# A change to a kernel

A Trainium2 kernel in raw Bass. Each change is traced through the code before it is run; then its result is given, and at the end why.

## The inputs

The reference program's inputs, by name, type and shape:

~~~text
L0_attn_a_x: float32 [4, 2048, 256]
L0_attn_a_W: float32 [256, 256]
L0_attn_a_b: float32 [256]
L0_attn_b_Wq: float32 [1024, 256]
L0_attn_b_bq: float32 [1024]
L0_attn_b_Wk: float32 [1024, 256]
L0_attn_b_bk: float32 [1024]
L0_attn_b_Wv: float32 [1024, 256]
L0_attn_b_bv: float32 [1024]
L0_attn_b_Wo: float32 [256, 1024]
L0_attn_b_bo: float32 [256]
L0_ffn_W_r: float32 [256, 256]
L0_ffn_W_k: float32 [256, 256]
L0_ffn_W_v: float32 [256, 256]
L0_ffn_mu_r: float32 [256]
L0_ffn_mu_k: float32 [256]
~~~

## The kernel

This version passes the check below. Parts that the changes do not touch are left out, as marked.

~~~python
from contextlib import ExitStack
import concourse.bass as bass
import numpy as np
from concourse import mybir
F32 = mybir.dt.float32
F32R = mybir.dt.float32r
F16 = mybir.dt.float16
ALU = mybir.AluOpType
ACT = mybir.ActivationFunctionType
AX = mybir.AxisListType
P = 128
BATCH, SEQ, C = 4, 2048, 256
NBLK = BATCH * SEQ // P
BPB = SEQ // P
CK = C // P
EPS = 1e-5
HEADS, HD = 16, 64
QKV = HEADS * HD
# ... lines 19 to 23 left out
class Need:
    def __init__(self, eng):
        self.eng = eng
    def __call__(self, sem, count):
        if not isinstance(count, int) or count > 0:
            self.eng.wait_ge(sem, count)
def identity(nc, pool, tile, made, n=1):
    nc.gpsimd.memset(tile[:, :], 0.0).then_inc(made, 1)
# ... lines 32 to 38 stand in the diff
    CPB = CHUNKS // BATCH
    SLOTS = 4
    R, K = 0, 1
    HIGH, LOW = 0, 1
    TERMS = ((HIGH, HIGH), (LOW, HIGH), (HIGH, LOW))
    def sem(what):
        return sems.enter_context(nc.semaphore(f"{name}_{what}"))
    with ExitStack() as mem:
        def sb(what, shape, dt=F32):
            return mem.enter_context(nc.sbuf_tensor(f"{name}_{what}", shape, dt))
        def bank(what):
            return mem.enter_context(nc.psum_tensor(f"{name}_{what}", [P, 2, 512], F32))
# ... lines 51 to 55 left out
        mv = sb("mv", [P, CB, 2])
        veps = sb("veps", [P, CB])
        rstd = sb("rstd", [P, CB])
        power = sb("power", [P, CB])
        one = sb("one", [P, CB])
        eps = sb("eps", [P, CB])
# ... lines 62 to 68 left out
        relu = sb("relu", [P, CK, N])
        act = sb("act", [P, CK, N])
        act_h = sb("act_h", [P, CK, N], F32R)
# ... lines 72 to 82 stand in the diff
        r_ps = bank("r_ps")
        v_ps = bank("v_ps")
        load = [sem(f"load{s}") for s in range(2)]
        stored = [sem(f"stored{s}") for s in range(2)]
        consts = sem("consts")
        ident_made = sem("ident_made")
        w_high = sem("w_high")
        w_low = sem("w_low")
        valued = sem("valued")
        stats_made = sem("stats_made")
        mv_made = sem("mv_made")
        veps_made = sem("veps_made")
        rstd_made = sem("rstd_made")
        xn_made = sem("xn_made")
# ... lines 97 to 112 left out
        if value is not None:
            value_wt, value_b = value
            wa = sb("wa", [P, CK, C])
            ba = sb("ba", [P, C])
# ... lines 117 to 144 left out
        def _(sp):
            need = Need(sp)
            if value is not None:
                for b in range(BATCH):
                    sp.dma_start(xn[:, b, :], x_in[1, b * BPB, :].partition_broadcast(P)).then_inc(value_in, 16)
            def fetch(c, s):
                sp.dma_start(x_raw[:, s % 2, :, :], chunk(x_in, c)).then_inc(load[s % 2], 16)
# ... lines 152 to 156 left out
            def store(c, s):
                sp.dma_start(chunk(x_out, c), x_new[:, s % 2, :, :]).then_inc(stored[s % 2], 16)
# ... lines 159 to 173 left out
        def _(pool):
            need = Need(pool)
            nc.gpsimd.memset(power[:, :], -0.5).then_inc(ident_made, 1)
# ... lines 177 to 183 stand in the diff
                nc.gpsimd.tensor_tensor(rstd[:, :], veps[:, :], power[:, :], ALU.pow).then_inc(made, 1)
            first = 1 if value is not None else 0
            if value is not None:
                pool.wait_ge(va_mv, 1)
                inverse_std(1, va_rstd)
            def next_value(b):
                if value is not None:
                    nc.gpsimd.tensor_copy(value_now[:, :], vb[:, b, :]).then_inc(value_now_made, 1)
            def take(b, slot, loads):
                pool.wait_ge(load[slot % 2], 16 * loads)
                if value is None:
# ... lines 195 to 200 left out
                nc.gpsimd.tensor_tensor(x[:, slot, :, :], x_raw[:, slot % 2, :, :], row,
                                        ALU.add).then_inc(valued, 1)
            def std_of(c):
                pool.wait_ge(mv_made, c + 1)
                need(xn_made, c)
                inverse_std(c + 1 + first, rstd_made)
            def step_of(c, s):
                pool.wait_ge(xt_made, c + 1)
                need(mix_made, 2 * c)
                nc.gpsimd.tensor_tensor(step[:, :, :], xt[:, s % 2, :, 1:N + 1], xt[:, s % 2, :, 0:N],
                                        ALU.subtract).then_inc(step_made, 1)
# ... lines 212 to 220 left out
            def add_gated(c, s):
# ... lines 222 to 224 left out
                nc.gpsimd.tensor_tensor(flat(x_new[:, s % 2, :, :]), flat(x[:, s % SLOTS, :, :]),
                                        flat(gated[:, :, :]), ALU.add).then_inc(x_made, 1)
# ... lines 227 to 246 left out
        def _(dve):
            need = Need(dve)
            def moments(src, n, made):
                for j in range(CB):
                    last = nc.vector.bn_stats(stats[:, j, :], src[:, j, :])
                last.then_inc(stats_made, 1)
                dve.wait_ge(stats_made, n)
                nc.vector.memset(carrier[:, :], 0.0)
                for j in range(CB):
                    last = nc.vector.bn_aggr(mv[:, j, :], stats[:, j, :])
                last.then_inc(made, 1)
            def normalize(src, made):
                for j in range(CB):
                    last = nc.vector.tensor_scalar(xn[:, j, :], src[:, j, :], mv[:, j, 0:1], rstd[:, j:j + 1],
                                                   ALU.subtract, ALU.mult)
                last.then_inc(made, 1)
            first = 1 if value is not None else 0
            if value is not None:
                dve.wait_ge(value_in, 16 * BATCH)
# ... lines 266 to 275 stand in the diff
                    nc.vector.tensor_tensor(vb[:, b, :], v_ps[:, b // 2, (b % 2) * C:(b % 2 + 1) * C],
                                            ba[:, :], ALU.add).then_inc(vb_made, 1)
            def moments_of(c, slot):
                dve.wait_ge(valued, c + 1)
                need(rstd_made, c)
                need(xn_made, c)
                moments(x[:, slot, :, :], c + 1 + first, mv_made)
            def normalize_of(c, slot):
                dve.wait_ge(rstd_made, c + 1)
                need(t_done, c)
                if value is not None:
                    dve.wait_ge(va_t, BATCH)
                normalize(x[:, slot, :, :], xn_made)
            def mix_of(c, s):
                dve.wait_ge(step_made, c + 1)
                for n, m in enumerate((K, R)):
# ... lines 292 to 298 left out
            def mix_low(c, n):
# ... lines 300 to 302 left out
                nc.vector.tensor_tensor(mix_l[:, m, :, :], mix[:, m, :, :], mix_h[:, m, :, :].bitcast(F32),
                                        ALU.subtract).then_inc(mixl_made, 1)
# ... lines 305 to 311 left out
            def act_low(c):
                for m in range(CK):
                    dve.wait_ge(acth_made, CK * c + m + 1)
                    need(v_done, 2 * c)
                    nc.vector.tensor_tensor(act_l[:, m, :], act[:, m, :], act_h[:, m, :].bitcast(F32),
                                            ALU.subtract).then_inc(actl_made, 1)
# ... lines 318 to 343 left out
        def _(act_e):
            need = Need(act_e)
# ... lines 346 to 357 stand in the diff
                    nc.scalar.activation(mix[:, b // 2, :, (b % 2) * P:(b % 2 + 1) * P],
                                         t_ps[:, :, b * P:(b + 1) * P], ACT.Copy).then_inc(va_xt, 1)
            def transposed(c, s):
                act_e.wait_ge(t_done, c + 1)
# ... lines 362 to 368 stand in the diff
                nc.scalar.activation(xt[:, s % 2, :, 0:1], before, ACT.Copy)
                nc.scalar.activation(xt[:, s % 2, :, 1:N + 1], t_ps[:, :, :], ACT.Copy).then_inc(xt_made, 1)
            def mix_high(c, n):
                m = (K, R)[n]
                act_e.wait_ge(mix_made, 2 * c + n + 1)
                need((k_done, r_done)[n], 2 * c)
                nc.scalar.activation(mix_h[:, m, :, :], mix[:, m, :, :], ACT.Copy).then_inc(mixh_made, 1)
            def act_high(c, m):
                act_e.wait_ge(act_made, CK * c + m + 1)
                need(v_done, 2 * c)
                nc.scalar.activation(act_h[:, m, :], act[:, m, :], ACT.Copy).then_inc(acth_made, 1)
# ... lines 380 to 382 left out
            def batch(act_e, b):
                for s in range(CPB):
# ... lines 385 to 387 left out
                    for m in range(CK):
                        act_e.wait_ge(k_done, CK * c + m + 1)
                        need(act_made, CK * (c - 1) + m + 1)
                        nc.scalar.activation(relu[:, m, :], k_ps[:, m, :], ACT.Relu).then_inc(relu_made, 1)
                    for m in range(CK):
                        act_e.wait_ge(relu_made, CK * c + m + 1)
# ... lines 394 to 402 left out
                    for h in range(2):
                        act_e.wait_ge(r_done, 2 * c + h + 1)
                        need(gated_made, 2 * (c - 1) + h + 1)
                        nc.scalar.activation(gate[:, h, :], r_ps[:, h, :], ACT.Sigmoid).then_inc(gate_made, 1)
            over_batches(batch)(act_e)
        @block.tensor
# ... lines 409 to 415 stand in the diff
                    for k in range(CK):
                        last = nc.tensor.transpose(t_ps[:, k, b * P:(b + 1) * P],
                                                   xn[:, b, k * P:(k + 1) * P], ident[:, :])
# ... lines 419 to 428 left out
            def transposes(c):
                pe.wait_ge(xn_made, c + 1)
                need(xt_made, c)
                for k in range(CK):
                    for j in range(CB):
                        last = nc.tensor.transpose(t_ps[:, k, j * P:(j + 1) * P],
# ... lines 435 to 441 stand in the diff
                    need(gated_made, 2 * (c - 1) + h + 1)
                    if value is not None and isinstance(c, int) and c == 0:
                        pe.wait_ge(vb_made, BATCH)
                    for j in range(2):
                        t = (2 * h + j) * P
                        for n, (wp, xp) in enumerate(TERMS):
                            for k in range(CK):
                                last = nc.tensor.matmul(
                                    v_ps[:, h, j * C:(j + 1) * C],
                                    (act_h, act_l)[xp][:, k, t:t + P], w_parts[wp][:, WV, k, :],
# ... lines 452 to 484 left out
def attention_phase(nc, sems, x_in, x_out, wq_t, wk_t, wv, wo_t, bq, bk, bv, bo, cos, sin, sin_neg):
    AHEAD = 2
    WCOLS = 8
# ... lines 488 to 490 left out
    QC, KC, VC = 0, QKV, 2 * QKV
    def sem(what):
        return sems.enter_context(nc.semaphore(f"at_{what}"))
    with ExitStack() as mem:
        def sb(what, shape, dt=F32):
            return mem.enter_context(nc.sbuf_tensor(f"at_{what}", shape, dt))
        def pb(what, shape):
            return mem.enter_context(nc.psum_tensor(f"at_{what}", shape, F32))
        w_h = sb("w_h", [P, CK, 3 * QKV], F32R)
        w_l = sb("w_l", [P, CK, 3 * QKV], F32R)
        wo_h = sb("wo_h", [P, WCOLS, C], F32R)
        wo_l = sb("wo_l", [P, WCOLS, C], F32R)
        raw = sb("raw", [P, 2, CK * QKV])
        cos_sb = sb("cos", [P, BPB, HD // 2])
        sin_sb = sb("sin", [P, BPB, HD // 2])
# ... lines 506 to 512 stand in the diff
        v_up = sb("v_up", [P, WCOLS])
        masks = sb("masks", [P, 3, 2 * P])
        mask_even = sb("mask_even", [P, 2 * P])
        ident = sb("ident", [P, P])
# ... lines 517 to 519 left out
        mv = sb("mv", [P, 2])
        veps = sb("veps", [P, 1])
        power = sb("power", [P, 1])
        eps = sb("eps", [P, 1])
        carrier = sb("carrier", [P, 2])
        pool_carrier = sb("pool_carrier", [P, 1])
        rstd = sb("rstd", [P, 1])
# ... lines 527 to 532 left out
        k_rope = sb("k_rope", [P, 2, 512])
        q_rope = sb("q_rope", [P, 2, 512])
        qt_h = sb("qt_h", [P, WCOLS, P], F32R)
        qt_l = sb("qt_l", [P, WCOLS, P], F32R)
        kt_h = sb("kt_h", [P, WCOLS, 2, P], F32R)
        kt_l = sb("kt_l", [P, WCOLS, 2, P], F32R)
        v_h = sb("v_h", [P, 2, HEADS, VE], F16)
        v_l = sb("v_l", [P, 2, HEADS, HD], F16)
        masked = sb("masked", [P, 2, GROUP, 2 * P])
# ... lines 542 to 551 stand in the diff
        pr_ps = pb("pr_ps", [P, 2, 512])
        c_ps = pb("c_ps", [P, 512])
        tb = [pb(f"tb{n}", [P, 512]) for n in range(3)]
        tab_in = sem("tab_in")
        raw_in = [sem("raw_in0"), sem("raw_in1")]
        made = sem("made")
        w_high = sem("w_high")
        w_low = sem("w_low")
        w_free = sem("w_free")
        v_bound = sem("v_bound")
        v_chain = sem("v_chain")
        v_scaled = sem("v_scaled")
        wo_scaled = sem("wo_scaled")
        bv_made = sem("bv_made")
        ob_done = sem("ob_done")
        out_bias_made = sem("out_bias_made")
        res_biased = sem("res_biased")
        wt_done = sem("wt_done")
        wt_high = sem("wt_high")
        wt_low = sem("wt_low")
# ... lines 572 to 575 left out
        mv_made = sem("mv_made")
        veps_made = sem("veps_made")
        rstd_made = sem("rstd_made")
        xn_made = sem("xn_made")
        tx_done = sem("tx_done")
        xt_high = sem("xt_high")
        xt_low = sem("xt_low")
        k_done = sem("k_done")
        q_done = sem("q_done")
        k_copied = sem("k_copied")
# ... lines 586 to 590 left out
        k_roped = sem("k_roped")
        q_roped = sem("q_roped")
        tk_done = sem("tk_done")
        tq_done = sem("tq_done")
        kt_high = sem("kt_high")
        kt_low = sem("kt_low")
# ... lines 597 to 630 left out
        def wait_turn(pe, what, n, i):
            at = TURNS.index((what, n)) - 3
            step = i
            while True:
                if at < 0:
                    at, step = at + len(TURNS), step - 1
                if isinstance(step, int) and step < 0:
                    pe.wait_ge(qt_low, 2)
                    pe.wait_ge(xt_low, AHEAD)
# ... lines 640 to 646 left out
        MADE = 3 + 6 + 5 + 1
# ... lines 648 to 658 left out
        def _(sp):
            need = Need(sp)
            for s in range(AHEAD):
                sp.dma_start(x_ln[:, s, :], x_in[:, s, :]).then_inc(ln_in[s], 16)
            def weights(n, ap):
# ... lines 664 to 671 left out
            for dst, src in tables:
                sp.dma_start(dst, src).then_inc(tab_in, 16)
            weights(2, wv)
            weights(3, wo_t)
            def pair(sp, j):
                for s in range(2):
                    i = 2 * j + s
                    if exists(j, s + AHEAD):
                        sp.wait_ge(xn_made, i + 1)
                        sp.dma_start(x_ln[:, s, :], x_in[:, i + AHEAD, :]).then_inc(ln_in[s], 16)
                    need(stored[s], count(j, s) - 16)
                    sp.dma_start(x_res[:, s, :], x_in[:, i, :]).then_inc(res_in[s], 16)
                    if exists(j, s - 1):
                        sp.wait_ge(x_made, i)
                        sp.dma_start(x_out[:, i - 1, :], x_res[:, 1 - s, :]).then_inc(stored[1 - s], 16)
            over_pairs(pair)(sp)
            sp.wait_ge(x_made, NBLK)
            sp.dma_start(x_out[:, NBLK - 1, :], x_res[:, 1, :]).then_inc(stored[1], 16)
            for s in range(2):
                sp.wait_ge(stored[s], 16 * NBLK // 2)
# ... lines 692 to 701 stand in the diff
            for m, half, kind in ((0, 0, own), (1, 0, own), (1, 1, past), (2, 0, past), (2, 1, own)):
                part = masks[:, m, half * P:(half + 1) * P]
                nc.gpsimd.affine_select(out=part, in_=part, **kind).then_inc(made, 1)
            nc.gpsimd.memset(kt_h[:, :, 1, :].bitcast(F32), 0.0).then_inc(made, 1)
            nc.gpsimd.memset(kt_l[:, :, 1, :].bitcast(F32), 0.0).then_inc(made, 1)
            nc.gpsimd.memset(v_h[:, 1, :, 0:HD], 0.0).then_inc(made, 1)
            nc.gpsimd.memset(v_h[:, :, :, HD:VE], 1.0).then_inc(made, 1)
# ... lines 709 to 720 stand in the diff
                nth = 4 * f + 2 * is_q + ch + 1
                if not is_q:
                    pool.wait_ge(k_copied, 2 * f + ch + 1)
                    nc.gpsimd.tensor_tensor(proj[:, ch, :], proj[:, ch, :],
                                            bias[:, QKV + ch * 512:QKV + ch * 512 + 512], ALU.add).then_inc(k_biased, 1)
                pool.wait_ge(biased_by, 2 * f + ch + 1)
                nc.gpsimd.tensor_tensor(pool_carrier[:, :], eps[:, :], eps[:, :], ALU.add)
# ... lines 728 to 731 left out
                pool.wait_ge(by, 2 * f + ch + 1)
                need(transposed, 2 * (f - 1) + ch + 1)
                nc.gpsimd.tensor_tensor(rope_sb[:, ch, :], by_cos[:, ch, :], by_sin[:, ch, :],
# ... lines 735 to 742 stand in the diff
            for ch in range(2):
                rope(0, ch, 0, queries)
            for ch in range(2):
                rope(1, ch, 1, keys)
            def pair(pool, j):
                for s in range(2):
                    i = 2 * j + s
                    if exists(j, s + 2):
                        inverse_std(i + 2)
                    pool.wait_ge(res_in[s], count(j, s))
                    pool.wait_ge(out_bias_made, 1)
                    nc.gpsimd.tensor_tensor(x_res[:, s, :], x_res[:, s, :], out_bias[:, :],
                                            ALU.add).then_inc(res_biased, 1)
# ... lines 756 to 763 left out
        def _(dve):
            need = Need(dve)
            def moments(t, slot, loaded):
                dve.wait_ge(ln_in[slot], loaded)
                nc.vector.bn_stats(stats[:, :], x_ln[:, slot, :]).then_inc(stats_made, 1)
                dve.wait_ge(stats_made, t + 1)
                need(rstd_made, t)
                nc.vector.memset(carrier[:, 0:1], 0.0)
                nc.vector.bn_aggr(mv[:, :], stats[:, :]).then_inc(mv_made, 1)
            def normalize(t, slot):
                dve.wait_ge(rstd_made, t + 1)
                need(tx_done, t)
                nc.vector.tensor_scalar(xn[:, :], x_ln[:, slot, :], mv[:, 0:1], rstd[:, :],
                                        ALU.subtract, ALU.mult).then_inc(xn_made, 1)
            def low(out, src, high, sem_, dt=F32):
                high = high.bitcast(F32) if dt is F32 else high
                nc.vector.tensor_tensor(out, src, high, ALU.subtract).then_inc(sem_, 1)
            def xt_low_of(t, slot, bank):
                dve.wait_ge(xt_high, t + 1)
                low(xt_l[:, slot, :, :], bank[:, 0:C].rearrange("p (k t) -> p k t", k=CK),
                    xt_h[:, slot, :, :], xt_low)
# ... lines 785 to 791 left out
                last.then_inc(by, 1)
            def key_sines(f, ch, n):
                sines(f, ch, n, k_biased, k_by)
# ... lines 795 to 800 stand in the diff
                                        ALU.add).then_inc(q_biased, 1)
            def kt_low_of(f, b, slot, bank):
                dve.wait_ge(kt_high, 2 * f + b + 1)
                low(kt_l[:, 4 * b:4 * b + 4, slot, :], bank[:, :].rearrange("p (k t) -> p k t", k=4),
                    kt_h[:, 4 * b:4 * b + 4, slot, :], kt_low)
            def qt_low_of(f, b, bank):
# ... lines 807 to 823 stand in the diff
                                    apply_absolute_value=True).then_inc(v_chain, 1)
            dve.wait_ge(v_chain, 1)
            nc.vector.tensor_scalar(v_down[:, :], wsum[:, :], float(np.sqrt(C)) / V_TOP, 1e-30, ALU.mult,
# ... lines 827 to 864 stand in the diff
                need(p_made, NG * bi + g - 1)
                nc.vector.memset(carrier[:, 1:2], 0.0)
                for h in range(GROUP):
                    last = nc.vector.tensor_tensor_reduce(
                        out=masked[:, g % 2, h, :], in0=s_ps[:, h % 2, (h // 2) * 2 * P:(h // 2 + 1) * 2 * P],
                        in1=masks[:, 2, :] if odd else mask_even[:, :], scale=1.0, scalar=-3e38,
                        op0=ALU.add, op1=ALU.max, accum_out=top[:, g % 2, h:h + 1])
                last.then_inc(top_made, 1)
                dve.wait_ge(top_made, NG * bi + g + 1)
                nc.vector.tensor_scalar(shift[:, g % 2, :], top[:, g % 2, :], -SCALE, None,
                                        ALU.mult).then_inc(shift_made, 1)
            def ct_low_of(bi, b):
# ... lines 877 to 883 stand in the diff
                    front, ahead = exists(j, s + 1), exists(j, s + 2)
                    def context(bi, g):
                        dve.wait_ge(pv_done, NG * bi + g + 1)
                        src = c_ps[:, 0:GROUP * VE].rearrange("p (h d) -> p h d", d=VE)
                        nc.vector.reciprocal(inv[:, :, :], src[:, :, HD:VE]).then_inc(inv_made, 1)
                        dve.wait_ge(inv_made, NG * bi + g + 1)
                        nc.vector.tensor_tensor(
                            ctx[:, g * GROUP * HD:(g + 1) * GROUP * HD].rearrange("p (h d) -> p h d", d=HD),
                            src[:, :, 0:HD], inv[:, :, :].broadcast_to([P, GROUP, HD]),
                            ALU.mult).then_inc(ctx_made, 1)
                    def pt_low_of(g):
                        for half in range(2):
                            n = 2 * g + half
                            dve.wait_ge(pt_high, 2 * NG * i + n + 1)
                            low(pt_l[:, g % 2, half, :], turn_bank("pt", n)[:, :], pt_h[:, g % 2, half, :],
                                pt_low, F16)
                    tops(i, s, 1)
                    if ahead:
                        moments(i + 2, s, count(j, s + 2))
# ... lines 903 to 906 left out
                    for ch in range(2):
                        dve.wait_ge(v_high, 2 * i + ch + 1)
                        nc.vector.tensor_tensor(v_l[:, s, 8 * ch:8 * ch + 8, :],
                                                pr_ps[:, ch, :].rearrange("p (h d) -> p h d", d=HD),
                                                v_h[:, s, 8 * ch:8 * ch + 8, 0:HD], ALU.subtract).then_inc(v_low, 1)
# ... lines 912 to 928 left out
                    if exists(j, s - 1):
                        dve.wait_ge(wo_done, i)
                        dve.wait_ge(res_biased, i)
                        nc.vector.tensor_tensor(x_res[:, 1 - s, :], c_ps[:, 0:C], x_res[:, 1 - s, :],
                                                ALU.add).then_inc(x_made, 1)
# ... lines 934 to 964 left out
            nc.vector.tensor_tensor(x_res[:, 1, :], c_ps[:, 0:C], x_res[:, 1, :], ALU.add).then_inc(x_made, 1)
        @block.scalar
        def _(act):
            def copy(out, in_, sem_):
                nc.scalar.activation(out, in_, ACT.Copy).then_inc(sem_, 1)
            def xt_high_of(t, slot, bank):
                act.wait_ge(tx_done, t + 1)
                copy(xt_h[:, slot, :, :], bank[:, 0:C].rearrange("p (k t) -> p k t", k=CK), xt_high)
            def kt_high_of(f, b, slot, bank):
                act.wait_ge(tk_done, 2 * f + b + 1)
                copy(kt_h[:, 4 * b:4 * b + 4, slot, :], bank[:, :].rearrange("p (k t) -> p k t", k=4), kt_high)
            def qt_high_of(f, b, bank):
                act.wait_ge(tq_done, 2 * f + b + 1)
                copy(qt_h[:, 4 * b:4 * b + 4, :], bank[:, :].rearrange("p (k t) -> p k t", k=4), qt_high)
            def keys_copy(f, ch):
# ... lines 980 to 1004 stand in the diff
                for h in range(GROUP):
                    last = nc.scalar.activation(prob[:, g % 2, h, :], masked[:, g % 2, h, :], ACT.Exp,
# ... lines 1007 to 1009 left out
            def pair(act, j):
                for s in range(2):
                    i = 2 * j + s
                    front, ahead = exists(j, s + 1), exists(j, s + 2)
                    def pt_high_of(g):
                        for half in range(2):
                            n = 2 * g + half
                            act.wait_ge(pt_done, 2 * NG * i + n + 1)
                            copy(pt_h[:, g % 2, half, :], turn_bank("pt", n)[:, :], pt_high)
                    exps(i, 1)
                    for ch in range(2):
                        act.wait_ge(vp_done, 2 * i + ch + 1)
                        Need(act)(pv_done, NG * i if exists(j, s - 1) else 0)
                        copy(v_h[:, s, 8 * ch:8 * ch + 8, 0:HD],
# ... lines 1024 to 1055 left out
        def _(pe):
# ... lines 1057 to 1060 left out
            def transpose_x(t, bank):
                pe.wait_ge(xn_made, t + 1)
# ... lines 1063 to 1065 left out
            def project(slot, ch, col, done):
                for n, (xp, wp) in enumerate(TERMS):
                    for k in range(CK):
                        last = nc.tensor.matmul(pr_ps[:, ch, :], xt[xp][:, slot, k, :], w[wp][:, k, col:col + 512],
# ... lines 1070 to 1072 left out
            def key(f, ch, slot):
                need(q_biased, 2 * (f - 1) + ch + 1)
                project(slot, ch, KC + ch * 512, k_done)
            def query(ch, slot, read, read_count):
                pe.wait_ge(read, read_count + ch + 1)
                project(slot, ch, QC + ch * 512, q_done)
            def transpose_context(b, bank):
                for a in range(4):
                    last = nc.tensor.transpose(bank[:, a * P:(a + 1) * P],
                                               ctx[:, (4 * b + a) * P:(4 * b + a + 1) * P], ident[:, :])
                last.then_inc(tc_done, 1)
            def transpose_rope(f, b, src, roped, bank, done):
                pe.wait_ge(roped, 2 * f + b + 1)
                for a in range(4):
                    last = nc.tensor.transpose(bank[:, a * P:(a + 1) * P], src[:, b, a * P:(a + 1) * P], ident[:, :])
# ... lines 1088 to 1093 stand in the diff
                                                start=n == 0 and a == 0, stop=n == 2 and a == WCOLS - 1)
                last.then_inc(wo_done, 1)
            def values_product(g):
# ... lines 1097 to 1103 left out
                        nc.tensor.matmul(out[:, 0:HD], ph, v_l[:, slot, head, :], start=False, stop=False)
                        last = nc.tensor.matmul(out, pl, v_h[:, slot, head, :], start=False, stop=slot == 1)
                last.then_inc(pv_done, 1)
# ... lines 1107 to 1142 stand in the diff
                need(top_made, NG * bi + g)
                for a in range(2):
                    for n, (qp, kp) in enumerate(TERMS):
                        for e in range(2):
                            rows = slice(e * HD, (e + 1) * HD)
                            last = nc.tensor.matmul(
                                s_ps[:, e, a * 2 * P:(a + 1) * 2 * P],
                                (qt_h, qt_l)[qp][rows, 2 * g + a, :],
                                (kt_h, kt_l)[kp][rows, 2 * g + a, :, :].rearrange("p s t -> p (s t)"),
# ... lines 1152 to 1159 stand in the diff
                    front, ahead = exists(j, s + 1), exists(j, s + 2)
                    def transpose_prob(g):
                        pe.wait_ge(p_made, NG * i + g + 1)
                        for half in range(2):
                            wait_turn(pe, "pt", 2 * g + half, i)
                            bank = turn_bank("pt", 2 * g + half)
                            for a in range(4):
                                h, slot = 2 * half + a // 2, a % 2
                                last = nc.tensor.transpose(bank[:, a * P:(a + 1) * P],
                                                           prob[:, g % 2, h, slot * P:(slot + 1) * P], ident[:, :])
                            last.then_inc(pt_done, 1)
                    scores(i, 1)
                    for ch in range(2):
                        if front:
                            pe.wait_ge(k_copied, 2 * (i + 1) + ch + 1)
                        else:
                            pe.wait_ge(q_biased, 2 * i + ch + 1)
                        project(s, ch, VC + ch * 512, vp_done)
# ... lines 1178 to 1216 left out
                    for ch in range(2):
                        if front and ch == 1:
                            wait_turn(pe, "tq", 1, i)
                            transpose_rope(i + 1, 1, q_rope, q_roped, turn_bank("tq", 1), tq_done)
                        if ahead:
                            pe.wait_ge(xt_low, i + 3)
                            key(i + 2, ch, s)
# ... lines 1224 to 1235 left out
            output(NBLK - 1)
def build(nc, x, wa_t, ba, wq_t, bq, wk_t, bk, wv, bv, wo_t, bo, wr_t, wkk_t, wvv_t, mu_r, mu_k, cos, sin, sin_neg,
          out):
# ... lines 1239 to 1247 stand in the diff
    lay = lambda a: np.ascontiguousarray(a.astype(np.float32).reshape(BPB, P, HD // 2).transpose(1, 0, 2))
    return lay(np.cos(angle)), lay(np.sin(angle)), lay(-np.sin(angle))
def kernel(**inputs):
# ... lines 1251 to 1255 left out
    a = {name: _np.asarray(value) for name, value in inputs.items()}
    cos, sin, sin_neg = rope_tables()
    arrays = {
        "x": lay(a["L0_attn_a_x"].reshape(NBLK, P, C).transpose(1, 0, 2)),
        "wa_t": lay(a["L0_attn_a_W"].T), "ba": lay(a["L0_attn_a_b"]),
        "wq_t": lay(a["L0_attn_b_Wq"].T), "bq": lay(a["L0_attn_b_bq"]),
        "wk_t": lay(a["L0_attn_b_Wk"].T), "bk": lay(a["L0_attn_b_bk"]),
        "wv": lay(a["L0_attn_b_Wv"]), "bv": lay(a["L0_attn_b_bv"].reshape(QKV // P, P).T),
        "wo_t": lay(a["L0_attn_b_Wo"].T), "bo": lay(a["L0_attn_b_bo"]),
        "wr_t": lay(a["L0_ffn_W_r"].T), "wkk_t": lay(a["L0_ffn_W_k"].T), "wvv_t": lay(a["L0_ffn_W_v"].T),
        "mu_r": lay(a["L0_ffn_mu_r"].reshape(CK, P).T), "mu_k": lay(a["L0_ffn_mu_k"].reshape(CK, P).T),
# ... lines 1267 to 1276 left out
~~~

## The check

Each version is built for the chip and then run in the instruction-level simulator with its race detector on. The run must end, and the outputs must be finite and agree with the reference within bounds. A version can fail by a data race, a semaphore race, a deadlock, NaN or inf, wrong values, a read of memory that it has not written, or a refusal by the build. The simulator fills memory that was never written with NaN and refuses most reads of bytes that still belong to an earlier tile.

## Change 1, to the kernel above

~~~diff
--- before.py
+++ after.py
@@ -32,7 +32,11 @@
     pool.wait_ge(made, n)
     nc.gpsimd.affine_select(out=tile[:, :], in_=tile[:, :], compare_op=ALU.not_equal, fill=1.0,
                             base=0, pattern=[[-1, P]], channel_multiplier=1).then_inc(made, 1)
-def ffn_phase(nc, sems, name, x_in, x_out, wr_t, wk_t, wv_t, mu_r, mu_k, value=None):
+def ffn_constants(nc, stack):
+    def sb(what, shape, dt=F32):
+        return stack.enter_context(nc.sbuf_tensor(f"ffn_{what}", shape, dt))
+    return (sb("w_h", [P, 3, CK, C], F32R), sb("w_l", [P, 3, CK, C], F32R), sb("mu", [P, 2, CK]), sb("ident", [P, P]))
+def ffn_phase(nc, sems, name, x_in, x_out, tiles, weights=None, value=None):
     CB = 4
     N = CB * P
     CHUNKS = NBLK // CB
@@ -72,11 +76,9 @@
         act_l = sb("act_l", [P, CK, N], F32R)
         gate = sb("gate", [P, 2, 2 * C])
         gated = sb("gated", [P, 2, 2 * C])
-        w_raw = sb("w_raw", [P, 3, CK, C])
-        w_h = sb("w_h", [P, 3, CK, C], F32R)
-        w_l = sb("w_l", [P, 3, CK, C], F32R)
-        mu = sb("mu", [P, 2, CK])
-        ident = sb("ident", [P, P])
+        if weights is not None:
+            w_raw = sb("w_raw", [P, 3, CK, C])
+        w_h, w_l, mu, ident = tiles
         WR, WK, WV = range(3)
         t_ps = bank("t_ps")
         k_ps = bank("k_ps")
@@ -177,7 +179,9 @@
             nc.gpsimd.memset(eps[:, :], EPS)
             nc.gpsimd.memset(one[:, :], 1.0)
             nc.gpsimd.memset(zero[:, :, :], 0.0).then_inc(ident_made, 1)
-            identity(nc, pool, ident, ident_made, 3)
+            if weights is not None:
+                identity(nc, pool, ident, ident_made, 3)
+            pool.wait_ge(ident_made, 2)
             def inverse_std(n, made):
                 nc.gpsimd.tensor_tensor(veps[:, :], mv[:, :, 1], eps[:, :], ALU.add).then_inc(veps_made, 1)
                 pool.wait_ge(veps_made, n)
@@ -266,10 +270,11 @@
                 moments(xn, 1, va_mv)
                 dve.wait_ge(va_rstd, 1)
                 normalize(xn, va_xn)
-            dve.wait_ge(consts, 16 * 5)
-            dve.wait_ge(w_high, 1)
-            nc.vector.tensor_tensor(w_l[:, :, :, :], w_raw[:, :, :, :], w_h[:, :, :, :].bitcast(F32),
-                                    ALU.subtract).then_inc(w_low, 1)
+            if weights is not None:
+                dve.wait_ge(consts, 16 * 5)
+                dve.wait_ge(w_high, 1)
+                nc.vector.tensor_tensor(w_l[:, :, :, :], w_raw[:, :, :, :], w_h[:, :, :, :].bitcast(F32),
+                                        ALU.subtract).then_inc(w_low, 1)
             if value is not None:
                 for b in range(BATCH):
                     dve.wait_ge(va_done, b + 1)
@@ -346,12 +351,14 @@
             if value is not None:
                 act_e.dma_start(wa[:, :, :], value_wt.rearrange("(k p) c -> p k c", p=P)).then_inc(wa_in, 16)
                 act_e.dma_start(ba[:, :], value_b.partition_broadcast(P)).then_inc(wa_in, 16)
-            for w, ap in ((WR, wr_t), (WK, wk_t), (WV, wv_t)):
-                act_e.dma_start(w_raw[:, w, :, :], ap.rearrange("(k p) c -> p k c", p=P)).then_inc(consts, 16)
-            act_e.dma_start(mu[:, R, :], mu_r).then_inc(consts, 16)
-            act_e.dma_start(mu[:, K, :], mu_k).then_inc(consts, 16)
-            act_e.wait_ge(consts, 16 * 5)
-            nc.scalar.activation(w_h[:, :, :, :], w_raw[:, :, :, :], ACT.Copy).then_inc(w_high, 1)
+            if weights is not None:
+                wr_t, wk_t, wv_t, mu_r, mu_k = weights
+                for w, ap in ((WR, wr_t), (WK, wk_t), (WV, wv_t)):
+                    act_e.dma_start(w_raw[:, w, :, :], ap.rearrange("(k p) c -> p k c", p=P)).then_inc(consts, 16)
+                act_e.dma_start(mu[:, R, :], mu_r).then_inc(consts, 16)
+                act_e.dma_start(mu[:, K, :], mu_k).then_inc(consts, 16)
+                act_e.wait_ge(consts, 16 * 5)
+                nc.scalar.activation(w_h[:, :, :, :], w_raw[:, :, :, :], ACT.Copy).then_inc(w_high, 1)
             if value is not None:
                 act_e.wait_ge(va_t, BATCH)
                 for b in range(BATCH):
@@ -362,7 +369,7 @@
                 need(mix_made, 2 * (c - 1))
                 if s % CPB == 0:
                     before = zero[:, :, :]
-                    act_e.wait_ge(ident_made, 4)
+                    act_e.wait_ge(ident_made, 2)
                 else:
                     before = xt[:, (s - 1) % 2, :, N:N + 1]
                     need(xt_made, c)
@@ -409,7 +416,8 @@
         def _(pe):
             need = Need(pe)
             w_parts = (w_h, w_l)
-            pe.wait_ge(ident_made, 4)
+            if weights is not None:
+                pe.wait_ge(ident_made, 4)
             if value is not None:
                 pe.wait_ge(va_xn, 1)
                 for b in range(BATCH):
@@ -435,7 +443,8 @@
                                                    xn[:, j, k * P:(k + 1) * P], ident[:, :])
                 last.then_inc(t_done, 1)
             transposes(0)
-            pe.wait_ge(w_low, 1)
+            if weights is not None:
+                pe.wait_ge(w_low, 1)
             def values(c):
                 pe.wait_ge(actl_made, CK * (c + 1))
                 for h in range(2):
@@ -506,7 +515,6 @@
         nsin_sb = sb("nsin", [P, BPB, HD // 2])
         bias = sb("bias", [P, 2 * QKV])
         bv_cols = sb("bv_cols", [P, WCOLS])
-        bv_wide = sb("bv_wide", [P, WCOLS, P])
         out_bias = sb("out_bias", [P, C])
         wsum = sb("wsum", [P, WCOLS])
         v_down = sb("v_down", [P, WCOLS])
@@ -542,10 +550,11 @@
         top = sb("top", [P, 2, GROUP])
         shift = sb("shift", [P, 2, GROUP])
         prob = sb("prob", [P, 2, GROUP, 2 * P])
+        bv_wide = prob[:, 0, :, :].rearrange("p a (b c) -> p (a b) c", b=2)
         pt_h = sb("pt_h", [P, 2, 2, 512], F16)
         pt_l = sb("pt_l", [P, 2, 2, 512], F16)
         inv = sb("inv", [P, GROUP, 1])
-        ctx = sb("ctx", [P, QKV])
+        ctx = raw[:, 1, 0:QKV]
         ct_h = sb("ct_h", [P, WCOLS, P], F32R)
         ct_l = sb("ct_l", [P, WCOLS, P], F32R)
         s_ps = pb("s_ps", [P, 2, 512])
@@ -692,10 +701,17 @@
         @block.gpsimd
         def _(pool):
             need = Need(pool)
+            def inverse_std(t):
+                pool.wait_ge(mv_made, t + 1)
+                need(xn_made, t)
+                nc.gpsimd.tensor_tensor(veps[:, :], mv[:, 1:2], eps[:, :], ALU.add).then_inc(veps_made, 1)
+                pool.wait_ge(veps_made, t + 1)
+                nc.gpsimd.tensor_tensor(rstd[:, :], veps[:, :], power[:, :], ALU.pow).then_inc(rstd_made, 1)
             nc.gpsimd.memset(power[:, :], -0.5)
             nc.gpsimd.memset(eps[:, :], EPS)
             nc.gpsimd.memset(masks[:, :, :], 0.0).then_inc(made, 1)
             identity(nc, pool, ident, made, 2)
+            inverse_std(0)
             past = dict(compare_op=ALU.is_ge, fill=MASKED, base=0, pattern=[[1, P]], channel_multiplier=-1)
             own = dict(compare_op=ALU.is_ge, fill=MASKED, base=0, pattern=[[-1, P]], channel_multiplier=1)
             nc.gpsimd.memset(masks[:, 0, P:2 * P], MASKED).then_inc(made, 1)
@@ -709,12 +725,6 @@
             nc.gpsimd.memset(v_l[:, 1, :, :], 0.0).then_inc(made, 1)
             pool.wait_ge(made, MADE - 1)
             nc.gpsimd.tensor_copy(mask_even[:, :], masks[:, 0, :]).then_inc(made, 1)
-            def inverse_std(t):
-                pool.wait_ge(mv_made, t + 1)
-                need(xn_made, t)
-                nc.gpsimd.tensor_tensor(veps[:, :], mv[:, 1:2], eps[:, :], ALU.add).then_inc(veps_made, 1)
-                pool.wait_ge(veps_made, t + 1)
-                nc.gpsimd.tensor_tensor(rstd[:, :], veps[:, :], power[:, :], ALU.pow).then_inc(rstd_made, 1)
             def rope(f, ch, n, kind):
                 biased_by, by, rope_sb, roped, transposed = kind
                 is_q = int(rope_sb is q_rope)
@@ -735,8 +745,7 @@
                                         ALU.add).then_inc(roped, 1)
             keys = (k_biased, k_by, k_rope, k_roped, tk_done)
             queries = (q_biased, q_by, q_rope, q_roped, tq_done)
-            for t in range(AHEAD):
-                inverse_std(t)
+            inverse_std(1)
             pool.wait_ge(tab_in, 16 * 7)
             for ch in range(2):
                 rope(0, ch, 0, keys)
@@ -795,6 +804,8 @@
             def query_sines(f, ch, n):
                 sines(f, ch, n, q_biased, q_by)
             def query_bias(f, ch):
+                if isinstance(f, int) and f == 0:
+                    dve.wait_ge(tab_in, 16 * 7)
                 dve.wait_ge(q_done, 2 * f + ch + 1)
                 dve.wait_ge(k_roped, 2 * f + ch + 1)
                 nc.vector.tensor_tensor(proj[:, ch, :], pr_ps[:, ch, :], bias[:, ch * 512:ch * 512 + 512],
@@ -807,17 +818,28 @@
                 dve.wait_ge(qt_high, 2 * f + b + 1)
                 low(qt_l[:, 4 * b:4 * b + 4, :], bank[:, :].rearrange("p (k t) -> p k t", k=4),
                     qt_h[:, 4 * b:4 * b + 4, :], qt_low)
-            for n, col in ((0, KC), (1, QC)):
+            def weights_low(n, col):
                 dve.wait_ge(w_high, n + 1)
                 for k in range(CK):
                     last = nc.vector.tensor_tensor(
                         w_l[:, k, col:col + QKV], raw[:, n, k * QKV:(k + 1) * QKV],
                         w_h[:, k, col:col + QKV].bitcast(F32), ALU.subtract)
                 last.then_inc(w_free, 1)
-            for t in range(AHEAD):
-                moments(t, t, 16)
-                normalize(t, t)
-                xt_low_of(t, t, tb[t])
+            def wv_low(n):
+                dve.wait_ge(wt_high, n + 1)
+                k, half = divmod(n, 2)
+                cols = VC + half * 512
+                nc.vector.tensor_tensor(w_l[:, k, cols:cols + 512], (s_ps[:, 0, :], s_ps[:, 1, :])[n % 2],
+                                        w_h[:, k, cols:cols + 512].bitcast(F32), ALU.subtract).then_inc(wt_low, 1)
+            moments(0, 0, 16)
+            normalize(0, 0)
+            moments(1, 1, 16)
+            weights_low(0, KC)
+            xt_low_of(0, 0, tb[0])
+            normalize(1, 1)
+            weights_low(1, QC)
+            xt_low_of(1, 1, tb[1])
+            key_sines(0, 0, 0)
             dve.wait_ge(raw_in[0], 32)
             wv_raw = raw[:, 0, :].rearrange("p (a c) -> p a c", a=WCOLS)
             nc.vector.tensor_reduce(wsum[:, :], wv_raw, AX.X, ALU.add,
@@ -827,38 +849,31 @@
                                     ALU.max).then_inc(v_chain, 1)
             dve.wait_ge(v_chain, 2)
             nc.vector.reciprocal(v_up[:, :], v_down[:, :]).then_inc(v_chain, 1)
+            key_sines(0, 1, 0)
             dve.wait_ge(v_chain, 3)
             for a in range(WCOLS):
                 last = nc.vector.tensor_scalar(wv_raw[:, a, :], wv_raw[:, a, :], v_up[:, a:a + 1], None, ALU.mult)
             last.then_inc(v_scaled, 1)
-            dve.wait_ge(tab_in, 16 * 7)
+            query_bias(0, 0)
+            query_sines(0, 0, 0)
+            kt_low_of(0, 0, 0, tb[0])
+            query_bias(0, 1)
+            query_sines(0, 1, 0)
             nc.vector.tensor_copy(bv_wide[:, :, :], bv_cols[:, :].unsqueeze(2).broadcast_to([P, WCOLS, P]))\
                 .then_inc(bv_made, 1)
+            kt_low_of(0, 1, 0, tb[1])
+            for n in range(2):
+                wv_low(n)
+            qt_low_of(0, 0, tb[2])
             dve.wait_ge(ob_done, 1)
             nc.vector.tensor_tensor(out_bias[:, :], c_ps[:, 0:C], out_bias[:, :], ALU.add).then_inc(out_bias_made, 1)
+            qt_low_of(0, 1, tb[0])
+            for n in range(2, 4):
+                wv_low(n)
             wo_raw = raw[:, 1, :].rearrange("p (a c) -> p a c", a=WCOLS)
             for a in range(WCOLS):
                 last = nc.vector.tensor_scalar(wo_raw[:, a, :], wo_raw[:, a, :], v_down[:, a:a + 1], None, ALU.mult)
             last.then_inc(wo_scaled, 1)
-            dve.wait_ge(w_high, 3)
-            nc.vector.tensor_tensor(wo_l[:, :, :], wo_raw, wo_h[:, :, :].bitcast(F32),
-                                    ALU.subtract).then_inc(w_low, 1)
-            for n in range(4):
-                dve.wait_ge(wt_high, n + 1)
-                k, half = divmod(n, 2)
-                cols = VC + half * 512
-                nc.vector.tensor_tensor(w_l[:, k, cols:cols + 512], (pr_ps[:, 0, :], pr_ps[:, 1, :])[n % 2],
-                                        w_h[:, k, cols:cols + 512].bitcast(F32), ALU.subtract).then_inc(wt_low, 1)
-            dve.wait_ge(made, MADE)
-            for ch in range(2):
-                key_sines(0, ch, 0)
-            for ch in range(2):
-                query_bias(0, ch)
-                query_sines(0, ch, 0)
-            for b in range(2):
-                kt_low_of(0, b, 0, tb[b])
-            for b in range(2):
-                qt_low_of(0, b, tb[(b + 2) % 3])
             key_sines(1, 0, 1)
             def tops(bi, odd, g):
                 dve.wait_ge(s_done, NG * bi + g + 1)
@@ -877,7 +892,12 @@
                 dve.wait_ge(ct_high, 2 * bi + b + 1)
                 low(ct_l[:, 4 * b:4 * b + 4, :], turn_bank("tc", b)[:, :].rearrange("p (k t) -> p k t", k=4),
                     ct_h[:, 4 * b:4 * b + 4, :], ct_low)
+            dve.wait_ge(made, MADE)
             tops(0, False, 0)
+            dve.wait_ge(w_high, 3)
+            nc.vector.tensor_tensor(wo_l[:, :, :], wo_raw, wo_h[:, :, :].bitcast(F32),
+                                    ALU.subtract).then_inc(w_low, 1)
+            dve.wait_ge(w_low, 1)
             def pair(dve, j):
                 for s in range(2):
                     i = 2 * j + s
@@ -980,25 +1000,31 @@
                 act.wait_ge(k_done, 2 * f + ch + 1)
                 Need(act)(q_roped, 2 * (f - 1) + ch + 1)
                 copy(proj[:, ch, :], pr_ps[:, ch, :], k_copied)
-            for n, col in ((0, KC), (1, QC)):
+            def weights_high(n, col):
                 act.wait_ge(raw_in[n], 16)
                 copy(w_h[:, :, col:col + QKV], raw[:, n, :].rearrange("p (k c) -> p k c", k=CK), w_high)
-            for t in range(AHEAD):
-                xt_high_of(t, t, tb[t])
-            act.wait_ge(wo_scaled, 1)
-            copy(wo_h[:, :, :], raw[:, 1, :].rearrange("p (a c) -> p a c", a=WCOLS), w_high)
-            for n in range(4):
+            def wv_high(n):
                 act.wait_ge(wt_done, n + 1)
                 k, half = divmod(n, 2)
-                copy(w_h[:, k, VC + half * 512:VC + half * 512 + 512], pr_ps[:, n % 2, :], wt_high)
+                copy(w_h[:, k, VC + half * 512:VC + half * 512 + 512], s_ps[:, n % 2, :], wt_high)
+            weights_high(0, KC)
+            xt_high_of(0, 0, tb[0])
+            weights_high(1, QC)
+            xt_high_of(1, 1, tb[1])
             for ch in range(2):
                 keys_copy(0, ch)
             for b in range(2):
                 kt_high_of(0, b, 0, tb[b])
+            for n in range(2):
+                wv_high(n)
             for b in range(2):
                 qt_high_of(0, b, tb[(b + 2) % 3])
-            for ch in range(2):
-                keys_copy(1, ch)
+            for n in range(2, 4):
+                wv_high(n)
+            keys_copy(1, 0)
+            act.wait_ge(wo_scaled, 1)
+            copy(wo_h[:, :, :], raw[:, 1, :].rearrange("p (a c) -> p a c", a=WCOLS), w_high)
+            keys_copy(1, 1)
             def exps(bi, g):
                 act.wait_ge(shift_made, NG * bi + g + 1)
                 Need(act)(pt_done, 2 * (NG * bi + g - 1))
@@ -1088,6 +1114,9 @@
                 last.then_inc(done, 1)
             def output(bi):
                 pe.wait_ge(ct_low, 2 * (bi + 1))
+                if isinstance(bi, int) and bi == 0:
+                    pe.wait_ge(w_low, 1)
+                    pe.wait_ge(out_bias_made, 1)
                 for n, (xp, wp) in enumerate(TERMS):
                     for a in range(WCOLS):
                         last = nc.tensor.matmul(c_ps[:, 0:C], (ct_h, ct_l)[xp][:, a, :], wo[wp][:, a, :],
@@ -1107,36 +1136,41 @@
             pe.wait_ge(made, 3)
             for t in range(AHEAD):
                 transpose_x(t, tb[t])
+            def wv_transposes(n):
+                pe.wait_ge(v_scaled, 1)
+                k, half = divmod(n, 2)
+                need(wt_low, n - 1)
+                for a in range(4):
+                    o = 4 * half + a
+                    last = nc.tensor.transpose(s_ps[:, n % 2, a * P:(a + 1) * P],
+                                               raw[:, 0, o * C + k * P:o * C + (k + 1) * P], ident[:, :])
+                last.then_inc(wt_done, 1)
+            pe.wait_ge(xt_low, 1)
+            pe.wait_ge(w_free, 1)
+            for ch in range(2):
+                key(0, ch, 0)
+            pe.wait_ge(w_free, 2)
+            for ch in range(2):
+                query(ch, 0, k_copied, 0)
+            pe.wait_ge(xt_low, AHEAD)
+            for b in range(2):
+                transpose_rope(0, b, k_rope, k_roped, tb[b], tk_done)
+            for n in range(2):
+                wv_transposes(n)
+            transpose_rope(0, 0, q_rope, q_roped, tb[2], tq_done)
             pe.wait_ge(bv_made, 1)
             pe.wait_ge(raw_in[1], 32)
             for a in range(WCOLS):
                 last = nc.tensor.matmul(c_ps[:, 0:C], bv_wide[:, a, :],
                                         raw[:, 1, a * C:(a + 1) * C], start=a == 0, stop=a == WCOLS - 1)
             last.then_inc(ob_done, 1)
-            pe.wait_ge(v_scaled, 1)
-            for n in range(4):
-                k, half = divmod(n, 2)
-                need(wt_low, n - 1)
-                for a in range(4):
-                    o = 4 * half + a
-                    last = nc.tensor.transpose(pr_ps[:, n % 2, a * P:(a + 1) * P],
-                                               raw[:, 0, o * C + k * P:o * C + (k + 1) * P], ident[:, :])
-                last.then_inc(wt_done, 1)
-            pe.wait_ge(w_free, 2)
-            pe.wait_ge(w_low, 1)
+            pe.wait_ge(kt_low, 1)
+            transpose_rope(0, 1, q_rope, q_roped, tb[0], tq_done)
+            for n in range(2, 4):
+                wv_transposes(n)
+            for ch in range(2):
+                key(1, ch, 1)
             pe.wait_ge(wt_low, 4)
-            pe.wait_ge(xt_low, AHEAD)
-            pe.wait_ge(out_bias_made, 1)
-            for ch in range(2):
-                key(0, ch, 0)
-            for ch in range(2):
-                query(ch, 0, k_copied, 0)
-            for b in range(2):
-                transpose_rope(0, b, k_rope, k_roped, tb[b], tk_done)
-            for b in range(2):
-                if b == 1:
-                    pe.wait_ge(kt_low, 1)
-                transpose_rope(0, b, q_rope, q_roped, tb[(b + 2) % 3], tq_done)
             def scores(bi, g):
                 pe.wait_ge(qt_low, 2 * bi + g // 2 + 1)
                 pe.wait_ge(kt_low, 2 * bi + g // 2 + 1)
@@ -1152,8 +1186,6 @@
                                 start=n == 0, stop=n == 2)
                 last.then_inc(s_done, 1)
             scores(0, 0)
-            for ch in range(2):
-                key(1, ch, 1)
             def pair(pe, j):
                 for s in range(2):
                     i = 2 * j + s
@@ -1239,9 +1271,10 @@
     x1 = nc.dram_tensor("x_after_ffn", (P, NBLK, C), F32, kind="Internal").ap()
     x2 = nc.dram_tensor("x_after_attention", (P, NBLK, C), F32, kind="Internal").ap()
     with ExitStack() as sems:
-        ffn_phase(nc, sems, "f1", x, x1, wr_t, wkk_t, wvv_t, mu_r, mu_k, value=(wa_t, ba))
+        tiles = ffn_constants(nc, sems)
+        ffn_phase(nc, sems, "f1", x, x1, tiles, weights=(wr_t, wkk_t, wvv_t, mu_r, mu_k), value=(wa_t, ba))
         attention_phase(nc, sems, x1, x2, wq_t, wk_t, wv, wo_t, bq, bk, bv, bo, cos, sin, sin_neg)
-        ffn_phase(nc, sems, "f2", x2, out, wr_t, wkk_t, wvv_t, mu_r, mu_k)
+        ffn_phase(nc, sems, "f2", x2, out, tiles)
 def rope_tables():
     freq = (1.0 / np.power(np.float32(10000.0), np.arange(0, HD, 2, dtype=np.float32) / np.float32(HD))).astype(np.float32)
     angle = np.arange(SEQ, dtype=np.float32)[:, None] * freq[None, :]
~~~

### Trace

1. Hunks in order.
- `ffn_constants`: `w_h`, `w_l`, `mu`, `ident` become persistent. `ffn_phase` takes `tiles`, `weights`.
- FFN: `w_raw`, the identity, the weight DMAs, `w_high`/`w_low` and the PE `ident_made` wait exist only with `weights`. Pool gains `ident_made` 2, and ACT's wait drops from 4 to 2.
- Attention memory: `bv_wide` becomes `prob[:, 0]`, and `ctx` becomes `raw[:, 1, 0:QKV]`.
- Pool: `inverse_std(0)` moves ahead of the masks.
- DVE: the prologue is reordered. `wv_low` reads `s_ps`, `tab_in` moves into `query_bias`, `made` moves to just before `tops`, and `wo_l` follows `tops`.
- ACT: same reordering. `wv_high` reads `s_ps`, and the `wo_h` copy is late.
- PE: `key(0)` comes early, wv transposes go to `s_ps`, `key(1)` comes before `scores(0, 0)`, and the `w_low` and `out_bias_made` waits move to `output(0)`.
- `build`: passes tiles to f1 and f2.

2. FFN constants: who writes them in f2? Nobody. f1 wrote `w_h` (ACT), `w_l` (DVE), `mu` (DMA, 80 on `consts`) and `ident` (Pool). The tiles sit on the outer `sems` stack, so attention cannot be allocated over them. All phases are separate blocks that already hand x1 and x2 over, and PE in f1 waits `ident_made` 4 and `w_low` 1. The block ends are left out. In f2 `ident_made` reaches exactly 2 (`power`, then `zero`). Pool waits 2, which covers `eps` and `one`, issued earlier on that queue. ACT reads `zero` after 2. Nothing printed in f2 still waits for 4, or for `consts`, `w_high` or `w_low`; the left-out lines cannot be checked.

3. Space in attention, bytes per partition. `w_h`+`w_l` 49152, `wo` pair 16384, `raw` 16384, tables 6144, `bias` 8192, `out_bias` 1024, masks 4096, `ident` 512. Rope outputs 8192, qt 8192, kt 16384, v 8256, `masked` 8192, `prob` 8192, pt 8192, ct 8192. That is 175680. Left-out declarations, sized from use: `x_ln` and `x_res` 4096, `xn` 1024, xt 4096, `proj`, `by_cos`, `by_sin` 12288, giving 197184. The persistent tiles add 6144+6144+16+512 = 12816, giving 210000, plus small tiles of some hundreds. The Trainium skill, page "SBUF — State Buffer", gives about 208 KiB usable, which is 212992. It fits by more than 2 KiB, though some sizes are inferred. Without the two aliases it would not fit.

4. Alias shapes: `prob[:, 0, :, :]` is [128, 4, 256], and splitting 256 by b=2 gives [128, 8, 128], equal to WCOLS by P. `ctx` is 1024 F32 columns of a 2048-column row. Both are SBUF with dim 0 untouched, legal for DVE writes and PE reads.

5. Pool start: does `inverse_std` read `power` and `eps` before they land? Inside `identity`, `pool.wait_ge(made, 2)` needs the `ident` memset, issued after both. `inverse_std(0)` waits `mv_made` 1, which DVE's first `moments(0, 0, 16)` gives with only `ln_in` behind it. No cycle. `inverse_std(1)` waits `mv_made` 2 and `xn_made` 1. DVE issues `normalize(0, 0)`, then `moments(1, 1, 16)`. Can `bn_aggr` overwrite `mv` while normalize reads it? The wait on `stats_made` 2 follows a `bn_stats` queued behind normalize, and `need(rstd_made, 1)` covers Pool's read of `mv`.

6. DVE and PE, first trips. DVE: `w_high` 1, `w_free` 1, `xt_low` 1 (ACT `xt_high` 1, PE `tx_done` 1, `xn_made` 1), normalize(1), `w_free` 2, `xt_low` 2. PE: transposes 0 and 1, then `xt_low` 1 and `w_free` 1, `key(0, ·)`, `w_free` 2, queries after `k_copied` 1 and 2. ACT gives `w_high` 1, `xt_high` 1, `w_high` 2, `xt_high` 2, then the copies. Each wait points backward.

7. `key_sines(0, 0, 0)` now precedes DVE's `tab_in` wait. Are the sine tables loaded? The body is partly left out, but it takes `k_biased`, and Pool increments that after `pool.wait_ge(tab_in, 16 * 7)`. The order is transitive. `bv_cols` is read after `query_bias(0, 0)` waited `tab_in` 112.

8. Rope chain: PE puts k into `tb[0]` and `tb[1]` after `xt_low` 2. k_roped 2 needs DVE's second key sines, reached after the `v_chain` work, which needs `raw_in[0]` 32; the DMA guard is left out and unchanged. DVE then runs `v_scaled`, q bias 0 (`k_roped` 1), `kt_low` 1, q bias 1, `bv_made`, `kt_low` 2. PE runs wv transposes 0 and 1 after `v_scaled`; ACT takes kt_high 1, 2, then wv_high 0, 1; DVE takes wv_low 0, 1. Then q into `tb[2]`, ACT qt_high, DVE qt_low 1. PE bias product waits `bv_made` and `raw_in[1]` 32, giving `ob_done`. q ch 1 goes into `tb[0]` after `kt_low` 1. Transposes 2, 3 follow, and ACT and DVE take them in the same order. No cycle.

9. `s_ps` banks: n=2 rewrites bank 0 after `need(wt_low, 1)`, n=3 rewrites bank 1 after 2. DVE's low waits `wt_high`, so ACT's read is finished too. `scores(0, 0)` writes both banks after `pe.wait_ge(wt_low, 4)`. `pr_ps`: `key(1, ch)` needs `q_biased` ch+1, which is the last reader; V waits `k_copied` 3 and 4 in the pair.

10. `made` MADE moved late: does `scores(0, 0)` read `kt_h` slot 1 before its memset? PE waited only `made` 3 directly. But PE waits `k_roped`, and Pool issues rope after `pool.wait_ge(made, MADE - 1)` = 14, which counts the kt and v memsets. Masks and `mask_even` are read in `tops` after MADE = 15. ACT's `v_h` copies come after exps on `shift_made`, later still.

11. `c_ps`: the `out_bias_made` wait now sits only in `output(0)`, while value products write `c_ps` earlier. Is DVE's out_bias read finished? It is issued before wv_low 2 and 3, and PE waited `wt_low` 4. Ordered. `output(0)` reading `wo_l`: even if `bi` were a register, `ct_low` comes from DVE past `dve.wait_ge(w_low, 1)`.

12. `raw[:, 1]`: the PE product reads it; DVE scales in place after `ob_done` 1; ACT copies after `wo_scaled`; DVE forms `wo_l` after `w_high` 3, then waits `w_low` 1 before any `ctx` write in the pair. `prob[:, 0]`: exps wait `shift_made` 1, issued after DVE waited `ob_done`, so PE's read of `bv_wide` is over.

13. Tail of the prologue: ACT does keys_copy(1, 0) before `wo_scaled`. DVE's wo scaling needs no key; `key_sines(1, 0, 1)` needs `k_biased` 3 from Pool after `k_copied` 3, already issued. Then `keys_copy(1, 1)` needs `k_done` 4 and `q_roped` 2, both independent of DVE's `tops`. `tops(0)` needs `s_done` 1. `tb[1]` in the first pair: `wait_turn` has `qt_low` 2, issued after `kt_low` 2.

14. Weighing: no fault was found in the printed lines. The riskiest new access is `ctx` over the scaled wo weights, closed by `dve.wait_ge(w_low, 1)` behind `w_high` 3; next is `c_ps`, closed by `wt_low` 4. The residual risk is SBUF space and the left-out lines. The forecast is a pass.

Verdict before the run: it passes the check (chance of passing: 85 in 100).

### Result

The version passed the check.

## Why change 1 passed

A near version failed with a data race:

~~~text
RaceCondition: Single-core race (core 0)
READ(f2_one) without proper synchronization with prior op WRITE(f2_one) which is Pool instruction #1205, but this READ is only synchronized with Pool instructions through #1202.
Prior Instruction I-6717 :  PL Memset out=[dt.float32@f2_one_set:[[4, 128], [1, 4]]] mode=Const constant=1065353216 
Current Instruction I-6720 :  PL TensorTensor wait:S[f2_load0]>=16 out=[dt.float32@f2_x_set:[[4096, 128], [1, 1024]]] in=[dt.float32@f2_x_raw_set:[[2048, 128], [1, 1024]], dt.float32@f2_one_set:[[4, 128], [1, 4], [0, 256]]] op=AluOpType.mult  update:S[f2_valued]++1
  Fil
~~~

From that version to this one:

~~~diff
--- before.py
+++ after.py
@@ -182,4 +182,5 @@
             if weights is not None:
                 identity(nc, pool, ident, ident_made, 3)
+            pool.wait_ge(ident_made, 2)
             def inverse_std(n, made):
                 nc.gpsimd.tensor_tensor(veps[:, :], mv[:, :, 1], eps[:, :], ALU.add).then_inc(veps_made, 1)
~~~

The easiest place to break is Pool's setup in the second FFN phase. `build` calls f2 without `weights`, so `identity(nc, pool, ident, ident_made, 3)` is skipped, and with it the wait inside that helper, `pool.wait_ge(made, n)` with n = 3. In the earlier kernel that wait ordered the memsets of `power`, `eps` and `one` before Pool's later reads, and still in f1 those of `power` and `eps`; the printed reader of `zero` is ACT, behind its own wait on `ident_made`. In f2, `pool.wait_ge(ident_made, 2)` replaces it. The `power` memset gives 1 and the `zero` memset gives 2; `eps` and `one` are issued between them, so the wait covers all four.

The near version lacks exactly that line. Its message names the pair: memset I-6717 writes `f2_one`, and TensorTensor I-6720 reads it waiting only on `S[f2_load0]>=16`, "only synchronized with Pool instructions through #1202" while the write is #1205. The load semaphore comes from a DMA and says nothing about the memset. The rule that Pool program order alone does not order this pair comes from the message. The GPSIMD page states the stale-read hazard for partitions written by a different core; both operands here are printed over 128 partitions, so whether the near version would go wrong on a chip is not run. The simulator pass settles nothing about the chip either.

The trace in hindsight. Step 2 decided it: "Pool waits 2, which covers `eps` and `one`". The counts 1 and 2 recount correctly, though the final weighing ranked `ctx` and `c_ps` above this place. One phrase is false. Step 11 says the `out_bias_made` wait "now sits only in `output(0)`"; Pool's pair also holds `pool.wait_ge(out_bias_made, 1)`, and `output(0)` is the only place on PE alone. Its conclusion stands through `wt_low` 4. The totals of step 3 recount to 175680, 197184 and 210000, but its left-out buffers were sized by inference; the pass settles that the kernel fits. Steps 2, 7 and 8 also leaned on left-out lines. The pass leaves no race or deadlock reported for the reordered prologue.

To carry over. When a helper is made conditional, look inside it for waits that also ordered neighbouring writes. Here, skipping `identity` in f2 removed the Pool wait protecting `one`, and a wait on `ident_made` outside the condition restores the order.
